# A change to a kernel

A Trainium2 kernel in Tile for eight cores. Each change is traced through the code before it is run; then its result is given, and at the end why.

## The inputs

From the reference program:

~~~python
kernel_name = 'mk_recurrent_d1_jaxref_r8_5989d0'
_drawn_inputs = setup_float32
def setup_float32(seed: int=0):
    np.random.seed(seed)
    _w = jnp.asarray
    def _L0_attn_setup():
        import jax, jax.numpy as jnp
        import numpy as np
        import math
        B, S, DM = (1, 256, 512)
        H, HKV, HD = (32, 8, 128)
        EPS = 1e-06
        NEG_INF = -1e+30
        def _alibi_slopes(n_heads: int) -> np.ndarray:
            start = 2 ** (-2 ** (-(math.log2(n_heads) - 3)))
            return np.array([start * start ** i for i in range(n_heads)], dtype=np.float32)
        def _rmsnorm(t, w):
            tf = t.astype(jnp.float32)
            inv = jax.lax.rsqrt(jnp.mean(tf * tf, axis=-1, keepdims=True) + EPS)
            return (tf * inv * w).astype(t.dtype)
        key = jax.random.key(0)
        ks = jax.random.split(key, 5)
        std = 0.02
        return {'x': jax.random.normal(ks[0], (B, S, DM), dtype=jnp.float32), 'Wq': jax.random.normal(ks[1], (H * HD, DM), dtype=jnp.float32) * std, 'Wk': jax.random.normal(ks[2], (HKV * HD, DM), dtype=jnp.float32) * std, 'Wv': jax.random.normal(ks[3], (HKV * HD, DM), dtype=jnp.float32) * std, 'Wo': jax.random.normal(ks[4], (H * HD, DM), dtype=jnp.float32).T * (std / math.sqrt(2 * 32)), 'q_norm_w': jnp.ones((HD,), dtype=jnp.float32), 'k_norm_w': jnp.ones((HD,), dtype=jnp.float32)}
    _L0_attn_in = _L0_attn_setup()
    def _L0_ffn_setup():
        import jax, jax.numpy as jnp
        import numpy as np
        ALPHA = 32
        R = 16
        SCALING = ALPHA / R
        key = jax.random.key(0)
        k1, k2, k3, k4 = jax.random.split(key, 4)
        B_, S, D = (4, 256, 512)
        H, r, O = (8, R, 512)
        x = jax.random.normal(k1, (B_, S, D), dtype=jnp.float32)
        A = jax.random.normal(k2, (H, r, D), dtype=jnp.float32) * 0.02
        Bm = jax.random.normal(k3, (H, O, r), dtype=jnp.float32) * 0.02
        Wr = jax.random.normal(k4, (H, D), dtype=jnp.float32) * 0.02
        br = jnp.zeros((H,), dtype=jnp.float32)
        return {'x': x, 'A': A, 'B': Bm, 'Wr': Wr, 'br': br}
    _L0_ffn_in = _L0_ffn_setup()
    _d = {'L0_attn_x': _L0_attn_in['x'], 'L0_attn_Wq': _L0_attn_in['Wq'], 'L0_attn_Wk': _L0_attn_in['Wk'], 'L0_attn_Wv': _L0_attn_in['Wv'], 'L0_attn_Wo': _L0_attn_in['Wo'], 'L0_attn_q_norm_w': _L0_attn_in['q_norm_w'], 'L0_attn_k_norm_w': _L0_attn_in['k_norm_w'], 'L0_ffn_A': _L0_ffn_in['A'], 'L0_ffn_B': _L0_ffn_in['B'], 'L0_ffn_Wr': _L0_ffn_in['Wr'], 'L0_ffn_br': _L0_ffn_in['br']}
    _x0 = _d['L0_attn_x']
    _d['L0_attn_x'] = jax.random.normal(jax.random.fold_in(jax.random.key(0), 1), (2, 512, 512), dtype=_x0.dtype)
    del _x0
    return _d
def setup_float32(seed=0):
    import zlib
    import numpy as np
    out = dict(_drawn_inputs(seed))
    spreads = {'L0_attn_q_norm_w': (1.0, 0.6), 'L0_attn_k_norm_w': (1.0, 0.6), 'L0_ffn_br': (0.0, 0.8)}
    factors = {'L0_attn_Wq': 8.0,
     'L0_attn_Wk': 8.0,
     'L0_attn_Wv': 8.0,
     'L0_attn_Wo': 8.0,
     'L0_ffn_A': 8.0,
     'L0_ffn_B': 8.0,
     'L0_ffn_Wr': 8.0}
    for name, (base, spread) in spreads.items():
        noise = np.random.default_rng([zlib.crc32(name.encode()), seed]).standard_normal(out[name].shape)
        drawn = base * np.exp(spread * noise) if base else spread * noise
        out[name] = jnp.asarray(drawn.astype(out[name].dtype))
    for name, factor in factors.items():
        out[name] = (out[name] * factor).astype(out[name].dtype)
    return out
def setup_inputs():
    return {k: jnp.asarray(v).astype(jnp.bfloat16) for k, v in setup_float32(0).items()}
~~~

## The kernel

This version passes the check below. Lines that stand in the diff are not repeated here, as marked.

~~~python
import ml_dtypes
import numpy as np
from concourse import mybir
import concourse.bass as bass
from concourse.libnrt import get_dma_mask_from_physical, logical_to_physical_core_id, PhysicalAddress
BF = mybir.dt.bfloat16
F32 = mybir.dt.float32
AF = mybir.ActivationFunctionType
# ... lines 9 to 15 stand in the diff
    return {
        "L0_attn_x": ("core_a", None, None),
        "L0_attn_Wq": (j, None),
        "L0_attn_Wk": (j, None),
        "L0_attn_Wv": (j, None),
        "L0_attn_Wo": (None, j),
        "L0_ffn_B": (None, j, None),
    }
def _ranks(arm):
    lg = arm.logical
    base = lg - lg % 8
    return lg % 8, [logical_to_physical_core_id(base + r, arm.node_id_4, trn_type="TRN2") for r in range(8)]
def _engines(src, dst, lo, n):
# ... lines 29 to 34 stand in the diff
    x, wq, wk, wv, wo = (ins["L0_attn_" + n] for n in ("x", "Wq", "Wk", "Wv", "Wo"))
    fa, fb, wr, br = (ins["L0_ffn_" + n] for n in ("A", "B", "Wr", "br"))
    qw, kw = ins["L0_attn_q_norm_w"], ins["L0_attn_k_norm_w"]
    pos = np.arange(P)
    rel = pos[None, :] - pos[:, None]
    tab_np = np.zeros((4, P, 2, 4, 4, P), np.float32)
    for c in range(4):
        for i in range(8):
            for d in range(4):
                dd = rel + P * d
                tab_np[c, :, i // 4, d, i % 4, :] = np.where(dd >= 0, np.exp(SHIFT - 2.0 ** (-0.25 * (8 * c + i + 1)) * dd), 0.0)
# ... lines 46 to 55 stand in the diff
        nc.sync.dma_start(out=xt[:, 0:1, :], in_=xv[:, 0:1, :])
        nc.scalar.dma_start(out=xt[:, 1:2, :], in_=xv[:, 1:2, :])
        nc.sync.dma_start(out=xt[:, 2:3, :], in_=xv[:, 2:3, :])
        nc.scalar.dma_start(out=xt[:, 3:4, :], in_=xv[:, 3:4, :])
# ... lines 60 to 81 stand in the diff
        nc.sync.dma_start(out=wrn[:], in_=wr[:, :])
        brt = cst.tile([P, 8], BF, name="brt")
        nc.sync.dma_start(out=brt[:], in_=br[:].partition_broadcast(P))
        fbn = cst.tile([P, 8, 16], BF, name="fbn")
        nc.sync.dma_start(out=fbn[:], in_=fb[:, :, :].rearrange("h o r -> o h r"))
        won = [cst.tile([P, 2, 1024], BF, name=f"won{i}") for i in range(2)]
# ... lines 88 to 280 stand in the diff
                b, j = r // 4, r % 4
                ts = []
                for o in range(4):
                    pa = PhysicalAddress.from_phys(ph[4 * b + o])
                    ts.append(bass.RemoteDMATransfer(
                        dma_engine_mask=_engines(ph[r], ph[4 * b + o], 4 * o, 4),
# ... lines 287 to 293 stand in the diff
            f1 = wrk.tile([P, P], F32, name="f1")
            nc.vector.tensor_tensor(f1[:], f0[:, 0, :], f0[:, 1, :], OP.add)
            nc.vector.tensor_tensor(f1[:], f1[:], gate[:, qb, :], OP.mult)
            fin = wrk.tile([P, P], BF, name="fin")
            nc.vector.tensor_tensor(fin[:], f1[:], xs[:, qb, :], OP.add)
            s_ga = cc.sems[4 + qb]
            for arm in tc.SwitchCoreId([ET.Pool], n=512):
                r, ph = _ranks(arm)
                b, j = r // 4, r % 4
                pa = PhysicalAddress.from_phys(ph[0])
                cc.remote_dma_fused([bass.RemoteDMATransfer(
# ... lines 305 to 326 stand in the diff
~~~

## The check

Each version is built for the chip and then run in the instruction-level simulator with its race detector on. The run must end, and the outputs must be finite and agree with the reference within bounds. A version can fail by a data race, a semaphore race, a deadlock, NaN or inf, wrong values, a read of memory that it has not written, or a refusal by the build. The simulator fills memory that was never written with NaN and refuses most reads of bytes that still belong to an earlier tile. Tile gives a tile its slot at its first write; tiles of one tag take their slots in the order in which the code first writes them, while other ready work may be reordered; a deadlock over slots is found when the kernel is built. The race detector takes semaphore waits and drains, with what follows from them, as order. Queue order serves between TensorE's matmuls and transposes, except in the row-tile case below; on another engine it does not order a compute instruction's write after an earlier compute instruction's read, whatever the distance. It also counts as data races, when nothing orders them, two engines on one PSUM bank and 32-partition quadrant, reads included; two matmuls from different row tiles of one tiling mode into one bank and quadrant; and two Pool instructions in which different Q7 cores both read or both write the same 16 partitions, the cores being counted from each operand's start partition. A wait on an engine's compute instruction covers its earlier compute instructions. Most reads of SBUF or PSUM bytes last written under another tensor's name are refused, padding included.

## Change 1, to the kernel above

~~~diff
--- before.py
+++ after.py
@@ -9,7 +9,8 @@
 OP = mybir.AluOpType
 AX = mybir.AxisListType
 ET = mybir.EngineType
-SHIFT = 31.0
+SHIFT = 13.0
+GUARD = 68.0 ** 2 / 128.0
 P = 128
 def input_shard_spec():
     j = ("core_b", "hbm")
@@ -29,6 +30,72 @@
     m = get_dma_mask_from_physical(src, dst)
     e = [k for k in range(16) if m >> k & 1]
     return sum(1 << k for k in e[lo:lo + n])
+class _Plan:
+    LAG = 0.13
+    def __init__(self, banks):
+        self.banks = banks
+        self.tasks = {}
+    def add(self, name, eng, deps=(), fn=None, take=None, give=(), ready=0.0, extra=0.0):
+        opts = eng if isinstance(eng, list) else [eng]
+        self.tasks[name] = dict(name=name, opts=opts, deps=tuple(deps), fn=fn, take=take, give=give, ready=ready, extra=extra)
+    def solve(self):
+        T = self.tasks
+        users = {n: [] for n in T}
+        for n, t in T.items():
+            for d in t["deps"]:
+                users[d].append(n)
+        rank = {}
+        def depth(n):
+            if n not in rank:
+                t = T[n]
+                rank[n] = min(c for _, c in t["opts"]) + t["extra"] + self.LAG + max([depth(u) for u in users[n]], default=0.0)
+            return rank[n]
+        for n in T:
+            depth(n)
+        givers = {}
+        for n, t in T.items():
+            for a in t["give"]:
+                givers.setdefault(a, set()).add(n)
+        slots = {b: [0.0] * k for b, k in self.banks.items()}
+        free, end, used, left, order = {}, {}, {}, set(T), []
+        while left:
+            cand = []
+            for n in left:
+                t = T[n]
+                if any(d not in end for d in t["deps"]):
+                    continue
+                base = max([end[d] + self.LAG for d in t["deps"]] + [t["ready"]])
+                if t["take"]:
+                    if not slots[t["take"]]:
+                        continue
+                    base = max(base, min(slots[t["take"]]) + self.LAG)
+                e, c = min(t["opts"], key=lambda o: max(base, free.get(o[0], 0.0)) + o[1])
+                cand.append((max(base, free.get(e, 0.0)), -rank[n], n, e, c))
+            assert cand, "no task can start: " + " ".join(sorted(left))
+            first = min(c[0] for c in cand)
+            best = min(cand)
+            same = [c for c in cand if c[3] == best[3] and c[0] <= first + 0.03]
+            start, _, n, e, c = min(same, key=lambda c: c[1])
+            t = T[n]
+            if t["take"]:
+                sl = slots[t["take"]]
+                sl.remove(min(sl))
+                used[n] = t["take"]
+            free[e] = start + c
+            end[n] = start + c + t["extra"]
+            for a in t["give"]:
+                givers[a].discard(n)
+                if not givers[a]:
+                    slots[used[a]].append(max(end[m] for m in T if a in T[m]["give"] and m in end))
+            order.append((start, len(order), n, e))
+            left.discard(n)
+        order.sort()
+        self.length = max(end.values())
+        return [(n, e) for _, _, n, e in order]
+    def issue(self):
+        for n, e in self.solve():
+            if self.tasks[n]["fn"]:
+                self.tasks[n]["fn"](e)
 def kernel(tc, ins, outs):
     nc = tc.nc
     out = outs[0]
@@ -46,10 +113,13 @@
     tab_t = nc.inline_tensor(tab_np.astype(ml_dtypes.bfloat16), name="decay")
     with (
         tc.sbuf_pool(name="cst", bufs=1) as cst,
-        tc.sbuf_pool(name="wrk", bufs=6) as wrk,
-        tc.psum_pool(name="psA", bufs=3) as psA,
-        tc.psum_pool(name="psB", bufs=3) as psB,
+        tc.sbuf_pool(name="wrk", bufs=4) as wrk,
+        tc.sbuf_pool(name="wk8", bufs=8) as wk8,
+        tc.sbuf_pool(name="wk20", bufs=20) as wk20,
+        tc.psum_pool(name="psR", bufs=2) as psR,
+        tc.psum_pool(name="psS", bufs=2) as psS,
         tc.psum_pool(name="psT", bufs=2) as psT,
+        tc.psum_pool(name="psV", bufs=2) as psV,
     ):
         xt = cst.tile([P, 4, 512], BF, name="xt")
         xv = x[0].rearrange("(t p) d -> p t d", p=P)
@@ -60,22 +130,21 @@
         nc.scalar.preload_act_table_set("natural_log_exp_and_others")
         wkn = cst.tile([P, 2, 512], BF, name="wkn")
         nc.sync.dma_start(out=wkn[:], in_=wk[:, :].rearrange("(g p) d -> p g d", p=P))
+        wqn = [cst.tile([P, 2, 512], BF, name=f"wqn{i}") for i in range(4)]
+        wqv = wq[:, :].rearrange("(i g p) d -> i p g d", i=4, p=P)
+        wvn = cst.tile([P, 2, 512], BF, name="wvn")
         qk_w = cst.tile([P, 2], BF, name="qk_w")
+        nc.sync.dma_start(out=wqn[0][:], in_=wqv[0])
         nc.sync.dma_start(out=qk_w[:, 0:1], in_=qw[:].rearrange("(p o) -> p o", o=1))
         nc.sync.dma_start(out=qk_w[:, 1:2], in_=kw[:].rearrange("(p o) -> p o", o=1))
-        wqn = [cst.tile([P, 2, 512], BF, name=f"wqn{i}") for i in range(4)]
-        wqv = wq[:, :].rearrange("(i g p) d -> i p g d", i=4, p=P)
-        nc.sync.dma_start(out=wqn[0][:], in_=wqv[0])
         nc.sync.dma_start(out=wqn[1][:], in_=wqv[1])
+        nc.sync.dma_start(out=wvn[:], in_=wv[:, :].rearrange("(g p) d -> p g d", p=P))
         pid = nc.sync.partition_id()
+        nc.sync.dma_start(out=wqn[2][:], in_=wqv[2])
         dtab = [cst.tile([P, 4, 4, P], BF, name=f"dtab{g}") for g in range(2)]
         tabv = tab_t[bass.ds(pid % 4, 1)].rearrange("o p g d h q -> g (o p) d h q")
-        wvn = cst.tile([P, 2, 512], BF, name="wvn")
-        nc.sync.dma_start(out=wvn[:], in_=wv[:, :].rearrange("(g p) d -> p g d", p=P))
+        nc.sync.dma_start(out=wqn[3][:], in_=wqv[3])
         nc.sync.dma_start(out=dtab[0][:], in_=tabv[0])
-        nc.sync.dma_start(out=wqn[2][:], in_=wqv[2])
-        nc.sync.dma_start(out=wqn[3][:], in_=wqv[3])
-        nc.sync.dma_start(out=dtab[1][:], in_=tabv[1])
         fan = cst.tile([P, 512], BF, name="fan")
         nc.sync.dma_start(out=fan[:], in_=fa[:, :, :].rearrange("h r d -> (h r) d"))
         wrn = cst.tile([8, 512], BF, name="wrn")
@@ -88,193 +157,311 @@
         wov = wo[:, :].rearrange("(i g p) d -> i p g d", i=2, p=P)
         for i in range(2):
             nc.sync.dma_start(out=won[i][:], in_=wov[i])
+        nc.sync.dma_start(out=dtab[1][:], in_=tabv[1])
         xs = cst.tile([P, 4, P], BF, name="xs")
         nc.sync.dma_start(out=xs[:], in_=xv[:, :, bass.ds((pid % 4) * P, P)])
+        ones = cst.tile([P, P], BF, name="ones")
+        nc.vector.memset(ones[:], 1.0)
         warm = cst.tile([P, 512], BF, name="warm")
         nc.vector.memset(warm[:], 0.0)
-        ones = cst.tile([P, P], BF, name="ones")
-        nc.vector.memset(ones[:], 1.0)
         epsq = cst.tile([P, 3], F32, name="epsq")
         nc.vector.memset(epsq[:, 0:1], 1e-6)
         nc.vector.memset(epsq[:, 1:2], 1e-5)
         nc.vector.memset(epsq[:, 2:3], P * 1e-6)
+        hot = cst.tile([P, 16], BF, name="hot")
+        nc.vector.memset(hot[:], 0.0)
+        nc.vector.memset(hot[:, 0:16:5], 1.0)
         ident = cst.tile([P, P], BF, name="ident")
         nc.gpsimd.affine_select(out=ident[:], in_=ones[:], pattern=[[1, P]], compare_op=OP.is_equal, fill=0.0, base=0, channel_multiplier=-1)
         vt = cst.tile([P, 4, 2, 129], BF, name="vt")
         nc.gpsimd.memset(vt[:, :, :, 128:129], 1.0)
         wqk = cst.tile([P, 1], F32, name="wqk")
         nc.gpsimd.tensor_tensor(wqk[:], qk_w[:, 0:1], qk_w[:, 1:2], OP.mult)
+        wab = cst.tile([P, 1], F32, name="wab")
+        gd = cst.tile([P, 2], BF, name="gd")
+        nc.gpsimd.memset(gd[:, 0:1], 1.0)
         big = cst.tile([P, 4, 2, 512], BF, name="big")
         recv = cst.tile([P, 4, 4, P], BF, name="recv")
-        for i in range(12):
-            ps = psB.tile([P, 512], F32, name="psb")
-            nc.tensor.matmul(ps[:], lhsT=ones[:], rhs=warm[:], start=True, stop=True)
+        def warm_up(n):
+            for i in range(n):
+                ps = psV.tile([P, 512], F32, name="psv")
+                nc.tensor.matmul(ps[:], lhsT=ones[:], rhs=warm[:], start=True, stop=True)
+        plan = _Plan({"R": 2, "S": 2, "V": 2, "T": 2})
+        add = plan.add
+        pool = {"R": (psR, "psr"), "S": (psS, "pss"), "V": (psV, "psv"), "T": (psT, "pst")}
+        eng = {"dve": nc.vector, "pool": nc.gpsimd}
+        bank = {}
+        def take(name, tag, shape, dt):
+            p, nm = pool[tag]
+            bank[name] = p.tile(shape, dt, name=nm)
+            return bank[name]
+        def copy(e, dst, src):
+            if e == "act":
+                nc.scalar.copy(dst, src)
+            else:
+                eng[e].tensor_copy(dst, src)
+        EV512 = [("dve", 0.35), ("act", 0.5)]
+        EV1024 = [("dve", 0.61), ("act", 0.92)]
+        EVF = [("dve", 0.61), ("act", 0.49)]
         st = cst.tile([P, 4, 6], F32, name="st")
         mv = cst.tile([P, 4, 2], F32, name="mv")
         rstd = cst.tile([P, 4], F32, name="rstd")
         xn = cst.tile([P, 4, 512], BF, name="xn")
         xnT = cst.tile([P, 4, 512], BF, name="xnT")
-        def stats(t):
-            nc.vector.bn_stats(out=st[:, t, :], in_=xt[:, t, :])
-            nc.vector.bn_aggr(out=mv[:, t, :], in_=st[:, t, :])
+        def ln(t):
             r = rstd[:, t:t + 1]
-            nc.scalar.activation(out=r, in_=mv[:, t, 1:2], func=AF.Ln, bias=epsq[:, 1:2])
-            nc.scalar.activation(out=r, in_=r, func=AF.Exp, scale=-0.5)
-        def norm(t):
-            nc.vector.tensor_scalar(xn[:, t, :], xt[:, t, :], mv[:, t, 0:1], rstd[:, t:t + 1], OP.subtract, OP.mult)
-            ps = psA.tile([P, 4, P], BF, name="ps")
-            for c in range(4):
-                nc.tensor.transpose(ps[:, c, :], xn[:, t, c * P:(c + 1) * P], ident[:])
-            nc.scalar.copy(xnT[:, :, t * P:(t + 1) * P], ps[:])
-        with tc.manual_schedule(engines={ET.Activation, ET.DVE}):
-            stats(0)
-            stats(1)
-            norm(0)
-            stats(2)
-            norm(1)
-            stats(3)
-            norm(2)
-            norm(3)
-        def transpose_rows(nat, nm, eng):
-            wt = cst.tile([P, 2, 4, P], BF, name=nm)
-            ps = psT.tile([P, 2, 4, P], BF, name="psT")
-            for g in range(2):
+            def stats(e):
+                nc.vector.bn_stats(out=st[:, t, :], in_=xt[:, t, :])
+                nc.vector.bn_aggr(out=mv[:, t, :], in_=st[:, t, :])
+            def rs(e):
+                nc.scalar.activation(out=r, in_=mv[:, t, 1:2], func=AF.Ln, bias=epsq[:, 1:2])
+                nc.scalar.activation(out=r, in_=r, func=AF.Exp, scale=-0.5)
+            def norm(e):
+                nc.vector.tensor_scalar(xn[:, t, :], xt[:, t, :], mv[:, t, 0:1], r, OP.subtract, OP.mult)
+            def tr(e):
+                ps = take(f"xT{t}", "R", [P, 4, P], BF)
                 for c in range(4):
-                    nc.tensor.transpose(ps[:, g, c, :], nat[:, g, c * P:(c + 1) * P], ident[:])
-            if eng == "v":
-                nc.vector.tensor_copy(wt[:], ps[:])
-            else:
-                nc.scalar.copy(wt[:], ps[:])
-            return wt
-        def project(wt, g):
-            ps = psA.tile([P, 512], F32, name="ps")
+                    nc.tensor.transpose(ps[:, c, :], xn[:, t, c * P:(c + 1) * P], ident[:])
+            add(f"st{t}", ("dve", 0.75), fn=stats, ready=2.4 + 0.4 * t)
+            add(f"rs{t}", ("act", 0.42), [f"st{t}"], rs)
+            add(f"xn{t}", ("dve", 0.33), [f"rs{t}"], norm)
+            add(f"xT{t}", ("pe", 0.4), [f"xn{t}"], tr, take="R")
+            add(f"xc{t}", EV512, [f"xT{t}"], lambda e: copy(e, xnT[:, :, t * P:(t + 1) * P], bank[f"xT{t}"][:]), give=[f"xT{t}"])
+        for t in range(4):
+            ln(t)
+        XC = [f"xc{t}" for t in range(4)]
+        wT = {}
+        def weight(nm, nat, ready):
+            wT[nm] = cst.tile([P, 2, 4, P], BF, name="wT" + nm)
+            def tr(e):
+                ps = take("wt" + nm, "T", [P, 2, 4, P], BF)
+                for g in range(2):
+                    for c in range(4):
+                        nc.tensor.transpose(ps[:, g, c, :], nat[:, g, c * P:(c + 1) * P], ident[:])
+            add("wt" + nm, ("pe", 0.55), [], tr, take="T", ready=ready)
+            add("we" + nm, EV1024, ["wt" + nm], lambda e: copy(e, wT[nm][:], bank["wt" + nm][:]), give=["wt" + nm])
+        weight("k", wkn, 4.4)
+        weight("q0", wqn[0], 5.2)
+        weight("q1", wqn[1], 6.0)
+        weight("v", wvn, 6.8)
+        weight("q2", wqn[2], 7.6)
+        weight("q3", wqn[3], 8.4)
+        def project(name, wt, g):
+            ps = take(name, "R", [P, 512], F32)
             for c in range(4):
                 nc.tensor.matmul(ps[:], lhsT=wt[:, g, c, :], rhs=xnT[:, c, :], start=(c == 0), stop=(c == 3))
-            return ps
         kT = cst.tile([P, 2, 512], BF, name="kT")
+        ksq = cst.tile([P, 2, 512], BF, name="ksq")
+        ksc = cst.tile([P, 8], F32, name="ksc")
+        kmn = cst.tile([P, 1], F32, name="kmn")
+        kbad = cst.tile([P, 1], BF, name="kbad")
+        flag = cst.tile([P, 1], F32, name="flag")
+        rcs = cst.tile([P, 8, 4, 1], F32, name="rcs")
+        def guard_row(e):
+            nc.vector.tensor_tensor(wab[:], wqk[:], wqk[:], OP.mult)
+            nc.vector.tensor_scalar(gd[:, 1:2], wab[:], -1.0, GUARD, OP.mult, OP.add)
+        add("gd", ("dve", 0.2), [], guard_row, ready=6.0)
+        def key(g):
+            add(f"kp{g}", ("pe", 1.07), XC + ["wek"], lambda e: project(f"kp{g}", wT["k"], g), take="R")
+            add(f"ksq{g}", ("act", 0.49), [f"kp{g}"], lambda e: nc.scalar.activation(out=ksq[:, g, :], in_=bank[f"kp{g}"][:], func=AF.Square), give=[f"kp{g}"])
+            add(f"kT{g}", ("dve", 0.66), [f"kp{g}"], lambda e: nc.vector.tensor_scalar(kT[:, g, :], bank[f"kp{g}"][:], wqk[:], None, OP.mult), give=[f"kp{g}"])
+        key(0)
+        key(1)
+        def k_sums(e):
+            pk = take("ks", "S", [P, 8, 2], F32)
+            for g in range(2):
+                for kb in range(4):
+                    nc.tensor.matmul(pk[:, 4 * g + kb, :], lhsT=ksq[:, g, kb * P:(kb + 1) * P], rhs=gd[:], start=True, stop=True)
+        def k_scale(e):
+            nc.scalar.activation(out=ksc[:], in_=bank["ks"][:, :, 0], func=AF.Ln, scale=1.0, bias=epsq[:, 2:3])
+            nc.scalar.activation(out=ksc[:], in_=ksc[:], func=AF.Exp, scale=-0.5)
+        def k_bad(e):
+            nc.vector.tensor_reduce(kmn[:], bank["ks"][:, :, 1], AX.X, OP.min)
+            nc.vector.tensor_scalar(kbad[:], kmn[:], 0.0, None, OP.is_lt)
+        def k_count(e):
+            nc.tensor.matmul(take("kc", "S", [P, 1], F32)[:], lhsT=ones[:], rhs=kbad[:], start=True, stop=True)
+        def k_flag(e):
+            nc.vector.tensor_scalar(flag[:], bank["kc"][:], 0.5, None, OP.is_lt)
+            nc.vector.tensor_scalar(ksc[:], ksc[:], flag[:], None, OP.mult)
+        add("ks", ("pe", 0.25), ["ksq0", "ksq1", "gd"], k_sums, take="S")
+        add("kl", ("act", 0.35), ["ks"], k_scale, give=["ks"])
+        add("kb", ("dve", 0.3), ["ks"], k_bad, give=["ks"])
+        add("kc", ("pe", 0.06), ["kb"], k_count, take="S")
+        add("kf", ("dve", 0.3), ["kc", "kl"], k_flag, give=["kc"])
         qT = [cst.tile([P, 4, 512], BF, name=f"qT{g}") for g in range(2)]
-        ksc = cst.tile([P, 8], F32, name="ksc")
-        wkT = transpose_rows(wkn, "wkT", "v")
-        pk = psB.tile([P, 8], F32, name="psb")
+        qraw = [cst.tile([P, 4, 512], BF, name=f"qraw{g}") for g in range(2)]
+        ivb = [cst.tile([P, 4, 512], F32, name=f"ivb{g}") for g in range(2)]
+        iv = [cst.tile([4, 512], F32, name=f"iv{g}") for g in range(2)]
+        sqs = {}
+        def query(i):
+            g, h = i // 4, i % 4
+            raw = qraw[g][:, h, :]
+            w = f"q{i // 2}"
+            def square(e):
+                sqs[i] = wk8.tile([P, 512], BF, name="sq")
+                eng[e].tensor_tensor(sqs[i][:], raw, raw, OP.mult)
+            def qsum(e):
+                ps = take(f"qm{4 * g}", "T", [P, 512], F32) if h == 0 else bank[f"qm{4 * g}"]
+                nc.tensor.matmul(ps[0:4, :], lhsT=hot[:, 4 * h:4 * h + 4], rhs=sqs[i][:], start=(h == 0), stop=(h == 3))
+            add(f"qp{i}", ("pe", 1.07), XC + ["we" + w], lambda e: project(f"qp{i}", wT[w], i % 2), take="R")
+            add(f"qc{i}", EVF, [f"qp{i}"], lambda e: copy(e, raw, bank[f"qp{i}"][:]), give=[f"qp{i}"])
+            add(f"qs{i}", [("dve", 0.35), ("pool", 1.13)], [f"qc{i}"], square)
+            add(f"qm{i}", ("pe", 0.27), [f"qs{i}"] + ([f"qm{i - 1}"] if h else []), qsum, take=None if h else "T")
+            add(f"qd{i}", ("sp", 0.75), [f"qn{g}"], lambda e: nc.sync.dma_start(out=ivb[g][:, h, :], in_=iv[g][h:h + 1, :].unsqueeze(1).to_broadcast([1, P, 512])), extra=1.7)
+            add(f"qx{i}", ("dve", 0.61), [f"qd{i}"], lambda e: nc.vector.tensor_tensor(qT[g][:, h, :], raw, ivb[g][:, h, :], OP.mult))
+        def qnorm(g):
+            def fn(e):
+                nc.scalar.activation(out=iv[g][:], in_=bank[f"qm{4 * g}"][0:4, :], func=AF.Ln, scale=1.0 / P, bias=epsq[0:4, 0:1])
+                nc.scalar.activation(out=iv[g][:], in_=iv[g][:], func=AF.Exp, scale=-0.5)
+            add(f"qn{g}", ("act", 1.15), [f"qm{4 * g + 3}"], fn, give=[f"qm{4 * g}"])
         for g in range(2):
-            ps = project(wkT, g)
-            sq = wrk.tile([P, 512], BF, name="sq")
-            nc.scalar.activation(out=sq[:], in_=ps[:], func=AF.Square)
-            nc.vector.tensor_scalar(kT[:, g, :], ps[:], wqk[:], None, OP.mult)
-            for kb in range(4):
-                nc.tensor.matmul(pk[:, 4 * g + kb:4 * g + kb + 1], lhsT=sq[:, kb * P:(kb + 1) * P], rhs=ones[:, 0:1], start=True, stop=True)
-        nc.scalar.activation(out=ksc[:], in_=pk[:], func=AF.Ln, scale=1.0, bias=epsq[:, 2:3])
-        nc.scalar.activation(out=ksc[:], in_=ksc[:], func=AF.Exp, scale=-0.5)
-        def head(wt, g, dst):
-            ps = project(wt, g)
-            sq = wrk.tile([P, 512], BF, name="sq")
-            nc.scalar.activation(out=sq[:], in_=ps[:], func=AF.Square)
-            ss = psB.tile([P, 512], F32, name="psb")
-            nc.tensor.matmul(ss[:], lhsT=ones[:], rhs=sq[:], start=True, stop=True)
-            iv = wrk.tile([P, 512], F32, name="iv")
-            nc.scalar.activation(out=iv[:], in_=ss[:], func=AF.Ln, scale=1.0 / P, bias=epsq[:, 0:1])
-            nc.scalar.activation(out=iv[:], in_=iv[:], func=AF.Exp, scale=-0.5)
-            nc.vector.tensor_tensor(dst, ps[:], iv[:], OP.mult)
-        for i in range(2):
-            w = transpose_rows(wqn[i], f"wqT{i}", "v")
-            for g in range(2):
-                head(w, g, qT[0][:, 2 * i + g, :])
-        wvT = transpose_rows(wvn, "wvT", "v")
-        for h in range(2):
-            ps = psA.tile([P, 2, 2, P], F32, name="ps")
-            for t in range(2):
-                for c in range(4):
-                    nc.tensor.matmul(ps[:, t, :, :], lhsT=xnT[:, c, (2 * h + t) * P:(2 * h + t + 1) * P], rhs=wvT[:, :, c, :], start=(c == 0), stop=(c == 3))
-            nc.vector.tensor_copy(vt[:, 2 * h:2 * h + 2, :, 0:128], ps[:])
+            for i in range(4 * g, 4 * g + 4):
+                query(i)
+            qnorm(g)
+        def value(h):
+            def fn(e):
+                ps = take(f"vp{h}", "R", [P, 2, 2, P], F32)
+                for t in range(2):
+                    for c in range(4):
+                        nc.tensor.matmul(ps[:, t, :, :], lhsT=xnT[:, c, (2 * h + t) * P:(2 * h + t + 1) * P], rhs=wT["v"][:, :, c, :], start=(c == 0), stop=(c == 3))
+            add(f"vp{h}", ("pe", 1.1), [f"xc{2 * h}", f"xc{2 * h + 1}", "wev"], fn, take="R")
+            add(f"vc{h}", EVF, [f"vp{h}"], lambda e: copy(e, vt[:, 2 * h:2 * h + 2, :, 0:128], bank[f"vp{h}"][:]), give=[f"vp{h}"])
+        value(0)
+        value(1)
         art = cst.tile([P, 4, 136], BF, name="art")
-        ps = psT.tile([P, 4, 136], BF, name="psT")
-        for c in range(4):
-            nc.tensor.transpose(ps[:, c, 0:128], fan[:, c * P:(c + 1) * P], ident[:])
-            nc.tensor.transpose(ps[:, c, 128:136], wrn[:, c * P:(c + 1) * P], ident[0:8, 0:8])
-        nc.vector.tensor_copy(art[:], ps[:])
         fbT = cst.tile([P, P], BF, name="fbT")
-        ps = psT.tile([P, P], BF, name="psT")
-        nc.tensor.transpose(ps[:], fbn[:].rearrange("p h r -> p (h r)"), ident[:])
-        nc.vector.tensor_copy(fbT[:], ps[:])
         low = cst.tile([P, 4, 136], F32, name="low")
-        for h in range(2):
-            ps = psA.tile([P, 2, 136], F32, name="ps")
-            for t in range(2):
-                for c in range(4):
-                    nc.tensor.matmul(ps[:, t, :], lhsT=xnT[:, c, (2 * h + t) * P:(2 * h + t + 1) * P], rhs=art[:, c, :], start=(c == 0), stop=(c == 3))
-            nc.vector.tensor_copy(low[:, 2 * h:2 * h + 2, :], ps[:])
-        for i in range(2, 4):
-            w = transpose_rows(wqn[i], f"wqT{i}", "v")
-            for g in range(2):
-                head(w, g, qT[1][:, 2 * (i - 2) + g, :])
-        nc.gpsimd.memset(big[:], 0.0)
-        def ffn_gate():
-            lg = cst.tile([P, 4, 8], F32, name="lg")
+        lg = cst.tile([P, 4, 8], F32, name="lg")
+        mx = cst.tile([P, 4], F32, name="mx")
+        sm = cst.tile([P, 4], F32, name="sm")
+        ls = cst.tile([P, 4, P], BF, name="ls")
+        lsT = cst.tile([P, 4, P], BF, name="lsT")
+        sg = cst.tile([P, 4, P], F32, name="sg")
+        gate = cst.tile([P, 4, P], F32, name="gate")
+        def f_w1(e):
+            ps = take("fw1", "T", [P, 4, 136], BF)
+            for c in range(4):
+                nc.tensor.transpose(ps[:, c, 0:128], fan[:, c * P:(c + 1) * P], ident[:])
+                nc.tensor.transpose(ps[:, c, 128:136], wrn[:, c * P:(c + 1) * P], ident[0:8, 0:8])
+        def f_w2(e):
+            nc.tensor.transpose(take("fw2", "T", [P, P], BF)[:], fbn[:].rearrange("p h r -> p (h r)"), ident[:])
+        def f_low(h):
+            def fn(e):
+                ps = take(f"fl{h}", "R", [P, 2, 136], F32)
+                for t in range(2):
+                    for c in range(4):
+                        nc.tensor.matmul(ps[:, t, :], lhsT=xnT[:, c, (2 * h + t) * P:(2 * h + t + 1) * P], rhs=art[:, c, :], start=(c == 0), stop=(c == 3))
+            add(f"fl{h}", ("pe", 0.6), XC + ["fw1c"], fn, take="R")
+            add(f"flc{h}", [("dve", 0.35), ("act", 0.3)], [f"fl{h}"], lambda e: copy(e, low[:, 2 * h:2 * h + 2, :], bank[f"fl{h}"][:]), give=[f"fl{h}"])
+        def f_r1(e):
             nc.vector.tensor_tensor(lg[:], low[:, :, 128:136], brt[:].unsqueeze(1).to_broadcast([P, 4, 8]), OP.add)
-            mx = cst.tile([P, 4], F32, name="mx")
             nc.vector.tensor_reduce(mx[:], lg[:], AX.X, OP.max)
             nc.vector.tensor_tensor(lg[:], lg[:], mx[:].unsqueeze(2).to_broadcast([P, 4, 8]), OP.subtract)
-            nc.scalar.activation(out=lg[:], in_=lg[:], func=AF.Exp)
-            sm = cst.tile([P, 4], F32, name="sm")
+        def f_r3(e):
             nc.vector.tensor_reduce(sm[:], lg[:], AX.X, OP.add)
             nc.vector.reciprocal(sm[:], sm[:])
             nc.vector.tensor_tensor(lg[:], lg[:], sm[:].unsqueeze(2).to_broadcast([P, 4, 8]), OP.mult)
-            ls = cst.tile([P, 4, P], BF, name="ls")
+        def f_r4(e):
             for t in range(4):
-                nc.vector.tensor_tensor(ls[:, t, :].rearrange("p (h r) -> p h r", h=8), low[:, t, 0:128].rearrange("p (h r) -> p h r", h=8), lg[:, t, :].unsqueeze(2).to_broadcast([P, 8, 16]), OP.mult)
-            ps = psT.tile([P, 4, P], BF, name="psT")
+                nc.gpsimd.tensor_tensor(ls[:, t, :].rearrange("p (h r) -> p h r", h=8), low[:, t, 0:128].rearrange("p (h r) -> p h r", h=8), lg[:, t, :].unsqueeze(2).to_broadcast([P, 8, 16]), OP.mult)
+        def f_s(e):
+            ps = take("fs", "T", [P, 4, P], BF)
             for t in range(4):
                 nc.tensor.transpose(ps[:, t, :], ls[:, t, :], ident[:])
-            lsT = cst.tile([P, 4, P], BF, name="lsT")
-            nc.vector.tensor_copy(lsT[:], ps[:])
-            ps = psA.tile([P, 4, P], F32, name="ps")
+        def f_g(e):
+            ps = take("fg", "R", [P, 4, P], F32)
             for t in range(4):
                 nc.tensor.matmul(ps[:, t, :], lhsT=lsT[:, t, :], rhs=fbT[:], start=True, stop=True)
-            sg = cst.tile([P, 4, P], F32, name="sg")
-            nc.vector.tensor_scalar(sg[:], ps[:], -16.0, 40.0, OP.mult, OP.min)
+        def f_g2(e):
             nc.scalar.activation(out=sg[:], in_=sg[:], func=AF.Exp)
             nc.scalar.activation(out=sg[:], in_=sg[:], func=AF.Ln, bias=1.0)
             nc.scalar.activation(out=sg[:], in_=sg[:], func=AF.Exp, scale=-1.0)
-            gate = cst.tile([P, 4, P], F32, name="gate")
-            nc.vector.scalar_tensor_tensor(gate[:], ps[:], 16.0, sg[:], OP.mult, OP.mult)
-            return gate
+        add("fw1", ("pe", 0.35), [], f_w1, take="T", ready=11.5)
+        add("fw1c", EV512, ["fw1"], lambda e: copy(e, art[:], bank["fw1"][:]), give=["fw1"])
+        add("fw2", ("pe", 0.07), [], f_w2, take="T", ready=12.5)
+        add("fw2c", [("dve", 0.14), ("act", 0.2)], ["fw2"], lambda e: copy(e, fbT[:], bank["fw2"][:]), give=["fw2"])
+        f_low(0)
+        f_low(1)
+        add("fr1", ("dve", 0.6), ["flc0", "flc1"], f_r1)
+        add("fr2", ("act", 0.15), ["fr1"], lambda e: nc.scalar.activation(out=lg[:], in_=lg[:], func=AF.Exp))
+        add("fr3", ("dve", 0.6), ["fr2"], f_r3)
+        add("fr4", ("pool", 1.45), ["fr3"], f_r4)
+        add("fs", ("pe", 0.27), ["fr4"], f_s, take="T")
+        add("fsc", EV512, ["fs"], lambda e: copy(e, lsT[:], bank["fs"][:]), give=["fs"])
+        add("fg", ("pe", 0.27), ["fsc", "fw2c"], f_g, take="R")
+        add("fg1", ("dve", 0.61), ["fg"], lambda e: nc.vector.tensor_scalar(sg[:], bank["fg"][:], -16.0, 40.0, OP.mult, OP.min))
+        add("fg2", ("act", 1.6), ["fg1"], f_g2)
+        add("fg3", ("dve", 0.66), ["fg2"], lambda e: nc.vector.scalar_tensor_tensor(gate[:], bank["fg"][:], 16.0, sg[:], OP.mult, OP.mult), give=["fg"])
         woT = cst.tile([P, 8, 512], BF, name="woT")
-        def wo_transpose(hh):
-            ps = psT.tile([P, 2, 4, P], BF, name="psT")
-            for h in range(2):
-                for o in range(4):
-                    col = (2 * hh + h) * P
-                    nc.tensor.transpose(ps[:, h, o, :], won[o // 2][:, o % 2, col:col + P], ident[:])
-            dst = woT[:, 2 * hh:2 * hh + 2, :]
-            src = ps[:].rearrange("p h o q -> p h (o q)")
-            nc.vector.tensor_copy(dst, src)
-        def attend(qb, g, attnT):
-            av = [psB.tile([P, 2, 129], F32, name="psb") for _ in range(2)]
+        def wo_t(hh):
+            def fn(e):
+                ps = take(f"wo{hh}", "T", [P, 2, 4, P], BF)
+                for h in range(2):
+                    for o in range(4):
+                        col = (2 * hh + h) * P
+                        nc.tensor.transpose(ps[:, h, o, :], won[o // 2][:, o % 2, col:col + P], ident[:])
+            add(f"wo{hh}", ("pe", 0.55), [], fn, take="T", ready=15.5)
+            add(f"woc{hh}", EV1024, [f"wo{hh}"], lambda e: copy(e, woT[:, 2 * hh:2 * hh + 2, :], bank[f"wo{hh}"][:].rearrange("p h o q -> p h (o q)")), give=[f"wo{hh}"])
+        for hh in range(4):
+            wo_t(hh)
+        attnT = [cst.tile([P, 8, P], BF, name=f"attnT{qb}") for qb in range(4)]
+        pes, pds, ans = {}, {}, {}
+        def tile_of(g, qb, kb):
+            u, n = f"{g}{qb}", f"{g}{qb}{kb}"
+            def sc(e):
+                ps = take("s" + n, "S", [P, 4, P], F32)
+                nc.tensor.matmul(ps[:], lhsT=kT[:, g, kb * P:(kb + 1) * P], rhs=qT[g][:, :, qb * P:(qb + 1) * P], start=True, stop=True)
+            def ex(e):
+                pes[n] = wk8.tile([P, 4, P], BF, name="pe")
+                nc.scalar.activation(out=pes[n][:], in_=bank["s" + n][:], func=AF.Exp, scale=ksc[:, 4 * g + kb:4 * g + kb + 1])
+            def mul(e):
+                pds[n] = wk20.tile([P, 4, P], BF, name="pd")
+                eng[e].tensor_tensor(pds[n][:], pes[n][:], dtab[g][:, qb - kb, :, :], OP.mult)
+            def av(i):
+                def fn(e):
+                    a = take(f"a{i}{u}0", "V", [P, 2, 129], F32) if kb == 0 else bank[f"a{i}{u}0"]
+                    for h in range(2):
+                        nc.tensor.matmul(a[:, h, :], lhsT=pds[n][:, 2 * i + h, :], rhs=vt[:, kb, g, :], start=(kb == 0 and h == 0), stop=(kb == qb and h == 1))
+                return fn
+            add("s" + n, ("pe", 0.27), [f"qx{4 * g + h}" for h in range(4)] + [f"kT{g}"], sc, take="S")
+            add("e" + n, ("act", 0.58), ["s" + n, "kf"], ex, give=["s" + n])
+            add("m" + n, [("dve", 0.35), ("pool", 1.13)], ["e" + n], mul, ready=10.5 if g == 0 else 17.0)
+            for i in range(2):
+                add(f"a{i}{n}", ("pe", 0.14), ["m" + n, "vc0", "vc1"] + ([f"a{i}{u}{kb - 1}"] if kb else []), av(i), take=None if kb else "V")
+        def unit(g, qb):
+            u = f"{g}{qb}"
+            def norm(i):
+                def fn(e):
+                    if u not in ans:
+                        ans[u] = wk8.tile([P, 4, P], BF, name="an")
+                    a = bank[f"a{i}{u}0"]
+                    rc = rcs[:, 4 * g + qb, 2 * i:2 * i + 2, :]
+                    nc.vector.reciprocal(rc, a[:, :, 128:129])
+                    nc.vector.tensor_tensor(ans[u][:, 2 * i:2 * i + 2, :], a[:, :, 0:128], rc.to_broadcast([P, 2, P]), OP.mult)
+                return fn
+            def tr(e):
+                pt = take("t" + u, "T", [P, 4, P], BF)
+                for h in range(4):
+                    nc.tensor.transpose(pt[:, h, :], ans[u][:, h, :], ident[:])
             for kb in range(qb + 1):
-                ps = psA.tile([P, 4, P], F32, name="ps")
-                nc.tensor.matmul(ps[:], lhsT=kT[:, g, kb * P:(kb + 1) * P], rhs=qT[g][:, :, qb * P:(qb + 1) * P], start=True, stop=True)
-                pe = wrk.tile([P, 4, P], BF, name="pe")
-                nc.scalar.activation(out=pe[:], in_=ps[:], func=AF.Exp, scale=ksc[:, 4 * g + kb:4 * g + kb + 1])
-                pd = wrk.tile([P, 4, P], BF, name="pd")
-                (nc.gpsimd if qb == 3 and kb % 2 == 0 else nc.vector).tensor_tensor(pd[:], pe[:], dtab[g][:, qb - kb, :, :], OP.mult)
-                for h in range(4):
-                    nc.tensor.matmul(av[h // 2][:, h % 2, :], lhsT=pd[:, h, :], rhs=vt[:, kb, g, :], start=(kb == 0 and h % 2 == 0), stop=(kb == qb and h % 2 == 1))
-            an = wrk.tile([P, 4, P], BF, name="an")
-            rc = wrk.tile([P, 4, 1], F32, name="rc")
+                tile_of(g, qb, kb)
             for i in range(2):
-                nc.vector.reciprocal(rc[:, 2 * i:2 * i + 2, :], av[i][:, :, 128:129])
-                nc.vector.tensor_tensor(an[:, 2 * i:2 * i + 2, :], av[i][:, :, 0:128], rc[:, 2 * i:2 * i + 2, :].to_broadcast([P, 2, P]), OP.mult)
-            pt = psT.tile([P, 4, P], BF, name="psT")
-            for h in range(4):
-                nc.tensor.transpose(pt[:, h, :], an[:, h, :], ident[:])
-            nc.scalar.copy(attnT[:, 4 * g:4 * g + 4, :], pt[:])
-        def out_project(qb, attnT):
-            po = psA.tile([P, 512], F32, name="ps")
+                add(f"n{i}{u}", ("dve", 0.48), [f"a{i}{u}{qb}"], norm(i), give=[f"a{i}{u}0"])
+            add("t" + u, ("pe", 0.27), ["n0" + u, "n1" + u], tr, take="T")
+            add("c" + u, EV512, ["t" + u], lambda e: copy(e, attnT[qb][:, 4 * g:4 * g + 4, :], bank["t" + u][:]), give=["t" + u])
+        for g in range(2):
+            for qb in (3, 2, 1, 0):
+                unit(g, qb)
+        def o_proj(qb):
+            po = take(f"o{qb}", "R", [P, 512], F32)
             for h in range(8):
-                nc.tensor.matmul(po[:], lhsT=attnT[:, h, :], rhs=woT[:, h, :], start=(h == 0), stop=(h == 7))
+                nc.tensor.matmul(po[:], lhsT=attnT[qb][:, h, :], rhs=woT[:, h, :], start=(h == 0), stop=(h == 7))
+        def evac(qb):
             part = wrk.tile([P, 512], BF, name="part")
-            nc.scalar.copy(part[:], po[:])
+            nc.scalar.copy(part[:], bank[f"o{qb}"][:])
             return part
+        for qb in (3, 2):
+            add(f"o{qb}", ("pe", 2.1), ["c0%d" % qb, "c1%d" % qb] + [f"woc{i}" for i in range(4)], lambda e, qb=qb: o_proj(qb), take="R")
         def scatter(cc, qb, part):
             for arm in tc.SwitchCoreId([ET.Pool], n=512):
                 r, ph = _ranks(arm)
@@ -287,7 +474,7 @@
                         srcs=[part[:, o * P:(o + 1) * P]],
                         dsts=[bass.Dst(recv[:, qb, j, :], rid=pa.rid, pnc=pa.pnc, write_sem=cc.sems[qb].sem)]))
                 cc.remote_dma_fused(ts)
-        def gather(cc, qb, gate):
+        def gather(cc, qb):
             cc.wait_inc(cc.sems[qb], 16, acquire=[recv[:, qb, :, :]])
             f0 = wrk.tile([P, 2, P], F32, name="f0")
             nc.vector.tensor_tensor(f0[:], recv[:, qb, 0:2, :], recv[:, qb, 2:4, :], OP.add)
@@ -305,22 +492,22 @@
                     dma_engine_mask=_engines(ph[r], ph[0], 0, 8),
                     srcs=[fin[:]],
                     dsts=[bass.Dst(big[:, qb, b, j * P:(j + 1) * P], rid=pa.rid, pnc=pa.pnc, write_sem=s_ga.sem)])])
-            for arm in tc.SwitchCoreId([ET.Pool], n=512):
+            for arm in tc.SwitchCoreId([ET.Pool, ET.SP], n=512):
                 if arm.logical % 8 == 0:
                     cc.wait_inc(s_ga, 64, acquire=[big[:, qb, :, :]])
-            nc.sync.dma_start(out=out[:, qb * P:(qb + 1) * P, :].rearrange("b p d -> p b d"), in_=big[:, qb, :, :])
+                    nc.sync.dma_start(out=out[:, qb * P:(qb + 1) * P, :].rearrange("b p d -> p b d"), in_=big[:, qb, :, :])
+        ALL = {ET.Activation, ET.DVE, ET.PE, ET.Pool, ET.SP}
+        with tc.manual_schedule(engines=ALL):
+            warm_up(6)
+            plan.issue()
         with tc.collective(replica_groups=[list(range(8))], shared_outs=[recv[:], big[:]], sems=8) as cc:
-            parts = {}
-            for qb in (3, 2, 1, 0):
-                attnT = wrk.tile([P, 8, P], BF, name="attnT")
-                for g in range(2):
-                    attend(qb, g, attnT)
-                if qb == 3:
-                    gate = ffn_gate()
-                    for hh in range(4):
-                        wo_transpose(hh)
-                part = out_project(qb, attnT)
-                scatter(cc, qb, part)
-                if qb < 3:
-                    gather(cc, qb + 1, gate)
-            gather(cc, 0, gate)
+            scatter(cc, 3, evac(3))
+            scatter(cc, 2, evac(2))
+            o_proj(1)
+            gather(cc, 3)
+            scatter(cc, 1, evac(1))
+            o_proj(0)
+            gather(cc, 2)
+            scatter(cc, 0, evac(0))
+            gather(cc, 1)
+            gather(cc, 0)
~~~

### Trace

1. Hunks in order.
- Constants: `SHIFT` 31 to 13, new `GUARD = 68²/128 = 36.125`.
- New `_Plan`: a build-time list scheduler over task names and the PSUM tags R, S, V, T.
- Pools: `wrk` 6 to 4 slots, new `wk8` and `wk20`, PSUM pools psR/psS/psT/psV of 2 each.
- Load order on SP changed; `dtab[1]` goes behind `won`.
- New `hot`, `wab`, `gd`; the memset of `big` is gone.
- LN, weights, K, Q, V, FFN, attention and output projection become tasks. Q normalisation goes through `iv`, a broadcasting DMA and `ivb`. A guard flag multiplies `ksc`.
- `gather`: the output DMA moves inside the core-0 arm, the switch now names Pool and SP.
- Tail: `warm_up(6)` and the plan are issued under `manual_schedule`; `o_proj(1)` and `o_proj(0)` follow inside the collective.

2. PSUM space. Four pools of two slots give 8 banks. The largest tiles are `[P, 2, 2, P]` F32 = 2048 B and `[P, 2, 4, P]` BF = 2048 B, one bank each; `[P, 2, 129]` F32 is 1032 B. This fits 8 × 2 KiB.

3. SBUF. Per partition in KiB, roughly: `cst` 134 (`ivb` 16, `wT` 12, `dtab`, `won`, `big`, `qT`, `qraw`, `woT`, `attnT` and `wqn` 8 each, the rest smaller), `wk8` 24 (three tags of 8 × 1), `wk20` 20, `wrk` about 11. That is about 190 against the roughly 208 usable KiB that the Trainium skill's SBUF page gives. The margin is more than 5 KiB.

4. Does the issue order ever take a PSUM slot before its release is possible? `solve` starts a task at `end[d] + LAG` or later, and at `min(slots) + LAG` for a taker. A slot is appended only when `givers[a]` is empty, so every giver stands earlier in the sorted order. All takers are on "pe", whose starts are monotone. Readers against givers: `kp` by `ksq` and `kT`, both give; `ks` by `kl` and `kb`, both give; `fg` by `fg1` and `fg3`, where `fg3` gives and follows `fg1` through `fg2`; `a{i}{u}0` by `n{i}{u}`; `qm{4g}` by `qn{g}`. None is missing.

5. V with two slots: if `a0` of one unit and `a0` of another hold both, can they stick? `n0u` depends on `a0` of its own unit only, so each releases without its `a1`. T: `qm0` and `qm4` may be held together; `qm4` needs `weq2`, and `wtq1` is ready at 6.0, before any `qm` can start behind `XC` and a 1.07 projection. R: `o3` and `o2` have no givers, so any later taker would hit the assert. `o3` needs `c03` and `c13`, `o2` needs `c02` and `c12`, late in attention; `fl`, `fg` and `qp` all come much sooner. The assert is a build-time matter with a fixed task graph; the estimate makes it unlikely.

6. SBUF slots that the plan does not model. `pd`: tiles are 2 × (1+2+3+4) = 20 on 20 slots, no reuse. `sq`: 8 on 8. `an`: 8 on 8. `pe`: 20 on 8 slots, so exponential number 9 needs a released slot. An exponential costs 0.58 on ACT and its multiply 0.35 on DVE or 1.13 on Pool, so a backlog of eight is improbable, and a multiply needs only its own `pe` and `dtab`. A cycle would need earlier DVE or Pool work waiting on later ACT work. None shows.

7. Tasks' names and closures. `users[d]` would raise on a missing name; `xc0..3`, `wek`, `weq0..3`, `wev`, `fw1c`, `fw2c`, `woc0..3`, `c03`, `c13` are all added. Attention names such as `a0030`, `n003`, `t03` do not collide.

8. Q sums by hand. `hot[:, 0:16:5]` sets columns 0, 5, 10, 15. For h = 0 the slice 0:4 has its one at column 0; h = 2 uses 8:12, one at 10, column 2; h = 3 uses 12:16, one at 15, column 3. So row h of `ps[0:4]` receives head h, and the other heads add 0. Start is on h = 0, and the chain `qm{i-1}` keeps order. `iv[g]` is written on 4 partitions and read at `h:h+1`.

9. The broadcast DMA. Source `[1, P, 512]` with a zero middle step, destination `[P, 512]`, both F32 and both 65536 elements; the DMA page lets a source repeat. It is issued from SP without a cast. Whether the builder wants equal ranks is not visible, a small remaining risk. Each element of `ivb[g][:, h, :]` is written before `qx` reads it.

10. Values: `ks` column 0 gives Σk², column 1 gives Σk²(GUARD − w²). It goes negative only where Σk²w²/Σk² > 36. With w = exp(0.6(n1+n2)), the mean of w² is about 4; one weight of 150 on a k² of 14 times the mean adds about 16. The flag should remain 1. The score bound is 68, so 68 + 13 = 81 stays under the fp32 and bf16 limit near 88, and the reciprocal near e^−81 stays normal. The diagonal keeps each denominator above zero. The removed shift cancels in the quotient.

11. Accumulation groups. In `av` only kb = 0, h = 0 has start; h = 1 finds its columns' bits clear and overwrites, as the PSUM page allows. In `ks` each of the eight matmuls starts afresh with nothing to accumulate. In `vp` t = 0 is complete before t = 1 starts. All groups in one bank are sequential.

12. Engines: of the plan's tasks Pool gets only `qs`, `fr4` and `m`, with SBUF operands; PSUM copies choose among dve and act. All Pool operands start at partition 0, so each core keeps its own partitions. ACT and DVE reading one `kp` or `ks` bank belong to one tile, which Tile serialises.

13. `big` without the memset. Core 0 receives `big[:, qb, b, j*P:(j+1)*P]` from r = 0..7: b 0–1, j 0–3, complete. Eight senders with 8 engines give the awaited 64. Other cores now never read `big`, because the DMA is in the arm. Their `out` remains unwritten; earlier they wrote zeros, which could not match a per-core reference, so the compared output is presumably core 0's. The output handling is left out.

14. Is the DMA ordered after the wait? The wait has `acquire=[big[:, qb, :, :]]`, and SP reads the same region in the same arm, with SP now in the switch. Tile has the dependency to order. Cross-core: each core issues scatter 3 and 2 before its wait for 3; core 0's wait on 64 needs only the eight cores' `fin`, which depend on scatters already sent. No cycle.

15. `o_proj(1)` takes R after `evac(3)` was written in code, `o_proj(0)` after `evac(2)` and `evac(1)`; slots come free. `wrk` tags have at most 4 tiles each.

16. No fault is established. The riskiest new access is the SP read of `big` without its memset, closed by `cc.wait_inc(s_ga, 64, acquire=[big[:, qb, :, :]])` in the same arm. Remaining doubt lies with the broadcast DMA's shape, the arm-only DMA and unwritten `out` elsewhere. A pass is expected.

Verdict before the run: it passes the check (chance of passing: 73 in 100).

### Result

The version passed the check.

## Why change 1 passed

A near version deadlocked:

~~~text
concourse.bass_interp.DeadlockException: Deadlock detected!
Tile pd_645 (needed by I-646, InstTensorTensor from kernel.py::417) is waiting for a slot of tag 'pd' (without tag= or offset=, a tile's tag is its name) of pool 'wrk' (bufs=8); all of that tag's slots are held by pd_575, pd_584, pd_599, pd_608, pd_619, pd_625, pd_631, pd_639.
If the tiles on a line above must be live at the same time, raise bufs= for their tag or give some of them another tag.
Core 0, ins I-654, InstTensorTensor from kernel.py::417 deadlocked waiting for instruction I-646, InstTensorTensor from kernel.py::417 to start in instruction I-654
[cut]
~~~

From that version to this one:

~~~diff
--- before.py
+++ after.py
@@ -114,5 +114,7 @@
     with (
         tc.sbuf_pool(name="cst", bufs=1) as cst,
-        tc.sbuf_pool(name="wrk", bufs=8) as wrk,
+        tc.sbuf_pool(name="wrk", bufs=4) as wrk,
+        tc.sbuf_pool(name="wk8", bufs=8) as wk8,
+        tc.sbuf_pool(name="wk20", bufs=20) as wk20,
         tc.psum_pool(name="psR", bufs=2) as psR,
         tc.psum_pool(name="psS", bufs=2) as psS,
@@ -297,5 +299,5 @@
             w = f"q{i // 2}"
             def square(e):
-                sqs[i] = wrk.tile([P, 512], BF, name="sq")
+                sqs[i] = wk8.tile([P, 512], BF, name="sq")
                 eng[e].tensor_tensor(sqs[i][:], raw, raw, OP.mult)
             def qsum(e):
@@ -411,8 +413,8 @@
                 nc.tensor.matmul(ps[:], lhsT=kT[:, g, kb * P:(kb + 1) * P], rhs=qT[g][:, :, qb * P:(qb + 1) * P], start=True, stop=True)
             def ex(e):
-                pes[n] = wrk.tile([P, 4, P], BF, name="pe")
+                pes[n] = wk8.tile([P, 4, P], BF, name="pe")
                 nc.scalar.activation(out=pes[n][:], in_=bank["s" + n][:], func=AF.Exp, scale=ksc[:, 4 * g + kb:4 * g + kb + 1])
             def mul(e):
-                pds[n] = wrk.tile([P, 4, P], BF, name="pd")
+                pds[n] = wk20.tile([P, 4, P], BF, name="pd")
                 eng[e].tensor_tensor(pds[n][:], pes[n][:], dtab[g][:, qb - kb, :, :], OP.mult)
             def av(i):
@@ -432,5 +434,5 @@
                 def fn(e):
                     if u not in ans:
-                        ans[u] = wrk.tile([P, 4, P], BF, name="an")
+                        ans[u] = wk8.tile([P, 4, P], BF, name="an")
                     a = bank[f"a{i}{u}0"]
                     rc = rcs[:, 4 * g + qb, 2 * i:2 * i + 2, :]
~~~

The weakest place is the slots of `pd`. `_Plan` counts only the PSUM tags ("R", "S", "V", "T"), and `manual_schedule` fixes the resulting order on every engine. Nothing in `solve` knows that a multiply also needs an SBUF slot. `mul` allocates one `pd` per (g, qb, kb): 2 × (4 + 3 + 2 + 1) = 20 tiles. Each is freed only after its `a0` and `a1` matmuls, which wait for the two "V" banks and their turn on PE.

`pds[n] = wk20.tile(...)` with `bufs=20` gives every `pd` its own slot, so none waits for a release and the fixed order cannot close a cycle through this tag.

The near version took `pd` from `wrk` with `bufs=8`. Its message says that `pd_645`, needed by I-646, waits while eight earlier `pd` tiles hold all slots, and that I-654, another multiply, waits for I-646 to start. Likely the matmuls that would free a slot stood behind work needing a later multiply; the cut message does not name that link.

The deciding rule, shown by message and code: in a fixed order, a tag must have enough slots for every tile live at once. `sq` and `an` have 8 tiles on 8 slots. `pe` reuses 8 slots for 20 tiles, but its only reader is the multiply, and the run shows this order completes.

On a chip. No chip run of this version is shown, and a pass in the simulator leaves that open.

The trace in hindsight. The forecast was right. Step 6 decided it: it saw that the plan does not model SBUF slots and counted 20 `pd` tiles on 20 slots. One remark there is false: "a multiply needs only its own `pe` and `dtab`". With 20 slots its `pd` slot is always free, but `pd` tiles are first written in code order, so it also waits for the earlier multiplies to start, as I-654 does for I-646. Its closing of `pe`, "a backlog of eight is improbable", rested on planned costs; it leaves out that g = 1 multiplies have `ready=17.0`. The pass settles that, the planner assert of step 5 and the rank of the broadcast DMA in step 9. Step 13's "presumably core 0's" output was an inference from the zeros that the other cores wrote earlier; the pass shows only that the check accepts the unwritten `out` elsewhere. The last sentence of step 11 is false for `av`: where qb > 0, the sums of h = 0 and h = 1 are open together in one bank and take turns over kb. The single start, given at kb = 0 and h = 0, makes that safe.

To carry over. When a change fixes the order on all engines with a planner that models only PSUM slots, count the tiles of each SBUF tag against its `bufs` and follow what releases each one. A tag whose tiles are freed late, such as `pd`, needs slots for all tiles live at once.
